# A change to a kernel

A Trainium2 kernel in raw Bass. Each change is traced through the code before it is run; then its result is given, and at the end why.

## The inputs

From the reference program:

~~~python
kernel_name = 'mk_cond_seq_d2_seqx_r4_797be2'
~~~

The reference program's inputs, by name, type and shape:

~~~text
x: float32 [8, 256, 256]
cond_256: float32 [8, 64]
fside_BxS_0: float32 [8, 256]
L0_cond_Wd: float32 [128, 256]
L0_cond_bd: float32 [128]
L0_cond_Wu: float32 [256, 128]
L0_cond_bu: float32 [256]
L0_cond_Wdd: float32 [32768, 64]
L0_cond_bdd: float32 [32768]
L0_cond_Wdu: float32 [32768, 64]
L0_cond_bdu: float32 [32768]
L1_cond_W_t1: float32 [256, 64]
L1_cond_b_t1: float32 [256]
L1_cond_W_t2: float32 [256, 256]
L1_cond_b_t2: float32 [256]
L1_cond_W_c: float32 [1536, 256]
L1_cond_b_c: float32 [1536]
L1_cond_W_qkv: float32 [768, 256]
L1_cond_b_qkv: float32 [768]
L1_cond_W_o: float32 [256, 256]
L1_cond_b_o: float32 [256]
L1_cond_W_f1: float32 [1024, 256]
L1_cond_b_f1: float32 [1024]
L1_cond_W_f2: float32 [256, 1024]
L1_cond_b_f2: float32 [256]
~~~

## The kernel

This version passes the check below. Parts that the changes do not touch are left out, as marked.

~~~python
import concourse.bass as bass
from concourse import mybir
from contextlib import ExitStack
FP32 = mybir.dt.float32
F32R = mybir.dt.float32r
ALU = mybir.AluOpType
ACT = mybir.ActivationFunctionType
AX = mybir.AxisListType
B = 8
P = 256
D = 256
BN = 128
HC = 64
NH, DH = 16, 16
F = 1024
KT = D // 128
TT = P // 128
FT = F // 128
EPS = 1e-5
DELTA_SCALE = 0.1
G, HALF, PP = 2, 2, 4
SET = G * HALF
STK = 3 * DH
MROW = 2 * STK
STACK_DMAS = HALF
STACK_PARTS = ((0, 1, 2), (0, 2, 1))
KH = 2
NCHUNK = 16
CHUNK = 2048
RING = 3
C_BD, C_BT1, C_BT2, C_EMB = 0, 1, 3, 5
C_BC = C_EMB + KT * B
C_BQKV = C_BC + 8 * B
C_BF1 = C_BQKV + 6 * B
C_END = C_BF1 + FT * B
T_G1, T_QB, T_KB, T_VB, T_G2, T_F1 = 0, 2, 4, 6, 8, 10
NPAR = 18
NPAR_A = 6
SM_STEPS = NH // 2 * TT
ST_STEPS = NH
SET_STEPS = ST_STEPS // SET
AHEAD = 2
S_BANKS = 3
B_Q, B_K, B_V = 1, 2, 0
M0, M1 = 3, 4
VAL = 5
X, Y = 6, 7
F1_BANKS = (Y, X, Y, X)
MAX_BANKS = (M0, M1)
MAX_BANKS_0 = (M0, M1, X, Y)
def build(nc, x_tok, x_feat, cols_in, hbd_in, ident_in, base_in, small_w, wc_in, wqkv_in, wf1_in, wdelta_in,
          wf2_in, wo_in, rows_in, bcrow_in, out):
    ctx = ExitStack()
    with ctx:
        def sb(name, shape, dt=FP32):
            return ctx.enter_context(nc.sbuf_tensor(name, shape, dt))
        def sem(name):
            return ctx.enter_context(nc.semaphore(name))
# ... lines 59 to 65 left out
        probs = [ring[:, i, :].rearrange("p (j t q) -> p j t q", j=PP, t=TT) for i in range(2)]
        gelu_f = ring[:, 0, :].rearrange("p (f n) -> p f n", f=FT)
        a2y, h2T_f = [ring[:, 2, i * 512:(i + 1) * 512].rearrange("p (k n) -> p k n", k=KT) for i in (2, 3)]
        x2 = [ring[:, 2, i * 512:(i + 1) * 512].rearrange("p (t n) -> p t n", t=TT) for i in range(2)]
        g_hi = sb("g_hi", [128, FT, P], F32R)
        g_lo = sb("g_lo", [128, FT, P], F32R)
        qk_parts = g_hi[:, :, :].rearrange("p (w h g) n -> p w h g n", w=2, h=2)
        arena = sb("arena", [128, 6656])
        wc = arena[:, 0:3072].rearrange("p (k n) -> p k n", k=KT)
# ... lines 75 to 79 left out
        def tile(at):
            return arena[:, at:at + 512].rearrange("p (t n) -> p t n", t=2)
# ... lines 82 to 127 left out
        PS = ctx.enter_context(nc.psum_tensor("PS", [128, 8, 512], FP32))
        def bank(n):
            return PS[:, n, :]
        qk_scr = nc.dram_tensor("qk_scr", (2, HALF * PP, 3, DH, G * P), FP32).ap()
        a_scr = nc.dram_tensor("a_scr", (B, 2 * D), FP32).ap()
        x1_scr = nc.dram_tensor("x1_scr", (B, P, D), FP32).ap()
        (ld_const, ld_small, ld_wc, ld_wqkv, ld_wf1, ld_x, ld_xT, ld_a12, stored, a_saved) = map(sem, (
            "ld_const", "ld_small", "ld_wc", "ld_wqkv", "ld_wf1", "ld_x", "ld_xT", "ld_a12", "stored", "a_saved"))
        (ld_rows, ld_x2, x1_saved, h1T_f_ready, h2T_f_ready) = map(sem, (
            "ld_rows", "ld_x2", "x1_saved", "h1T_f_ready", "h2T_f_ready"))
        ld_ring = [sem(f"ld_ring{i}") for i in range(RING)]
        (delta_done, delta_copied, deltaT_done, delta_ready) = map(sem, (
            "delta_done", "delta_copied", "deltaT_done", "delta_ready"))
        (pe_cond, act_cond, dve_cond, w_hi, w_lo, init_done, pool_init, ones_set) = map(sem, (
            "pe_cond", "act_cond", "dve_cond", "w_hi", "w_lo", "init_done", "pool_init",
            "ones_set"))
        (xb_ready, wd_ready, pa_ready, pt_ready, down_done, relu_ready, up_done, x1_ready, st1_ready, rs1_ready,
         h1_ready, h1tr_done, h1T_hi, h1T_lo, q_done, q_hi, q_lo, k_done, k_hi, k_lo, v_done, v_ready) = map(sem, (
            "xb_ready", "wd_ready", "pa_ready", "pt_ready", "down_done", "relu_ready", "up_done", "x1_ready",
            "st1_ready", "rs1_ready", "h1_ready", "h1tr_done", "h1T_hi", "h1T_lo", "q_done", "q_hi", "q_lo",
            "k_done", "k_hi", "k_lo", "v_done", "v_ready"))
        (q_saved, k_saved, q_stacked, k_stacked, sm_done, sm_read, mtr_done, negmaxT_ready, m_stacked, st_done,
         exp_done, pv_done, o_copied, otr_done, rden_ready, o_ready, ontr_done, oT_hi, oT_lo, wo_done) = map(sem, (
            "q_saved", "k_saved", "q_stacked", "k_stacked", "sm_done", "sm_read", "mtr_done", "negmaxT_ready",
            "m_stacked", "st_done", "exp_done", "pv_done", "o_copied", "otr_done", "rden_ready", "o_ready",
            "ontr_done", "oT_hi", "oT_lo", "wo_done"))
        (abias_ready, x2base_ready, a1o_ready, x2_ready, st2_ready, rs2_ready, h2_ready, x2b_ready, h2tr_done, h2T_hi,
         h2T_lo, f1_done, gelu_done, g_hi_done, g_lo_done, f2_done, a2y_ready, x3_ready, ve1_ready, ve2_ready,
         bns1_ready, bns2_ready) = map(sem, (
            "abias_ready", "x2base_ready", "a1o_ready", "x2_ready", "st2_ready", "rs2_ready", "h2_ready", "x2b_ready",
            "h2tr_done", "h2T_hi", "h2T_lo", "f1_done", "gelu_done", "g_hi_done", "g_lo_done", "f2_done",
            "a2y_ready", "x3_ready", "ve1_ready", "ve2_ready",
            "bns1_ready", "bns2_ready"))
        def nth(b, n, k):
            return b * n + k
        def real(b):
            return not isinstance(b, int) or 0 <= b < B
        def later(b, n=1):
            return not isinstance(b, int) or b >= n
        def one(b):
            return b.unsqueeze(1).to_broadcast([128, TT, D])
        block = ctx.enter_context(nc.Block())
        @block.sync
        def _(sp):
            def load_chunk(n):
                if n >= RING:
                    if n - RING < NCHUNK:
                        sp.wait_ge(delta_done, n - RING + 1)
                src = wdelta_in[n] if n < NCHUNK else (wf1_in, wf2_in, wo_in)[n - NCHUNK]
                sp.dma_start(ring[:, n % RING, 0:src.shape[1]], src).then_inc(ld_ring[n % RING], 16)
            def load_front(b, par_):
                if later(b):
                    sp.wait_ge(down_done, nth(b, 1, 0))
                sp.dma_start(xT, x_feat[bass.ds(b, 1)].rearrange("o (k p) n -> p (o k) n", p=128)).then_inc(ld_xT, 16)
                if later(b, 2):
                    sp.wait_ge(x1_saved, nth(b - 1, 16, 0))
                    sp.wait_ge(h1_ready, nth(b - 1, 1, 0))
                sp.dma_start(x_in[par_], x_tok[bass.ds(b, 1)].rearrange("o (t p) n -> p (o t) n", p=128))\
                  .then_inc(ld_x, 16)
            def save_x1(b, par_):
                sp.wait_ge(x1_ready, nth(b, 1, 1))
                sp.dma_start(x1_scr[bass.ds(b, 1)].rearrange("o (t p) n -> p (o t) n", p=128), x_in[par_])\
                  .then_inc(x1_saved, 16)
            def store(b, par_):
                sp.wait_ge(x3_ready, nth(b, 1, 1))
                sp.dma_start(out[bass.ds(b, 1)].rearrange("o (t p) n -> p (o t) n", p=128), x2[par_])\
                  .then_inc(stored, 16)
            def load_residual(b, par_):
# ... lines 196 to 199 left out
                if not real(b + 2):
                    sp.wait_ge(x1_saved, nth(b, 16, 16))
                sp.dma_start(x2[par_], x1_scr[bass.ds(b, 1)].rearrange("o (t p) n -> p (o t) n", p=128))\
                  .then_inc(ld_x2, 16)
                sp.dma_start(a12[par_].rearrange("p t n -> p (t n)"),
                             a_scr[bass.ds(b, 1), :].to_broadcast([128, 2 * D])).then_inc(ld_a12, 16)
            def save_qk(b, w, hi, lo, saved, stacked):
                if later(b):
                    sp.wait_ge(stacked, nth(b, STACK_DMAS * 16, 0))
                first, second, last = STACK_PARTS[w]
                sp.wait_ge(hi, nth(b, 1, 1))
                for part in (first, second):
                    sp.dma_start(qk_scr[w, :, part], qk_parts[:, w, 0].rearrange("p g n -> p (g n)").bitcast(FP32))\
                      .then_inc(saved, 16)
                sp.wait_ge(lo, nth(b, 1, 1))
                sp.dma_start(qk_scr[w, :, last], qk_parts[:, w, 1].rearrange("p g n -> p (g n)").bitcast(FP32))\
                  .then_inc(saved, 16)
            def stack(b, w, dst, saved, done):
                sp.wait_ge(saved, nth(b, 48, 48))
                for half in range(HALF):
                    at = half * STK
                    to = dst[at:at + STK, half] if w == 0 else dst[at:at + STK]
                    sp.dma_start(to.rearrange("r j g n -> r j (g n)").bitcast(FP32),
                                 qk_scr[w, half * PP:(half + 1) * PP].rearrange("j part d n -> (part d) j n"))\
                      .then_inc(done, 16)
            def phase1(i, par_):
                if real(i + 2):
                    load_front(i + 2, par_)
                if real(i + 1):
                    save_qk(i + 1, 0, q_hi, q_lo, q_saved, q_stacked)
                if real(i):
                    sp.wait_ge(negmaxT_ready, nth(i, 1, 1))
                    sp.dma_start(q_stack[par_][MROW:MROW + 1].rearrange("o a j g n -> o (a j g) n").bitcast(FP32),
                                 negmaxT[:, :].bitcast(FP32)).then_inc(m_stacked, 16)
                if real(i + 1):
                    save_qk(i + 1, 1, k_hi, k_lo, k_saved, k_stacked)
                    stack(i + 1, 0, q_stack[1 - par_], q_saved, q_stacked)
                    stack(i + 1, 1, k_stack[1 - par_], k_saved, k_stacked)
            def phase2(i, par_):
                if real(i - 2):
                    store(i - 2, par_)
                if real(i):
                    load_residual(i, par_)
                if real(i + 2):
                    save_x1(i + 2, par_)
            sp.dma_start(cols[:, :], cols_in).then_inc(ld_const, 16)
            sp.dma_start(hbd[:, :, :], hbd_in).then_inc(ld_const, 16)
# ... lines 247 to 266 left out
                load_chunk(n)
            sp.wait_ge(dve_cond, 3)
            sp.dma_start(a_scr, a_sb[:, :]).then_inc(a_saved, 16)
            save_x1(0, 0)
            save_qk(0, 0, q_hi, q_lo, q_saved, q_stacked)
            save_qk(0, 1, k_hi, k_lo, k_saved, k_stacked)
            sp.wait_ge(pool_init, 5)
            stack(0, 0, q_stack[0], q_saved, q_stacked)
            stack(0, 1, k_stack[0], k_saved, k_stacked)
            load_front(2, 0)
            save_x1(1, 1)
            save_qk(1, 0, q_hi, q_lo, q_saved, q_stacked)
            save_qk(1, 1, k_hi, k_lo, k_saved, k_stacked)
            stack(1, 0, q_stack[1], q_saved, q_stacked)
            stack(1, 1, k_stack[1], k_saved, k_stacked)
            sp.wait_ge(negmaxT_ready, 1)
            sp.dma_start(q_stack[0][MROW:MROW + 1].rearrange("o a j g n -> o (a j g) n").bitcast(FP32),
                         negmaxT[:, :].bitcast(FP32)).then_inc(m_stacked, 16)
            sp.wait_ge(a_saved, 16)
            sp.wait_ge(w_lo, 4)
# ... lines 287 to 298 left out
        def _(pool):
            def rstd(b, st_ready, mv, ve, ve_ready, rs, rs_ready):
# ... lines 301 to 303 left out
                pool.tensor_tensor(rs[:, :], ve[:, :], neghalf[:, :], ALU.pow).then_inc(rs_ready, 1)
            def biased(b, par_):
                pool.wait_ge(ld_x, nth(b, 16, 16))
                pool.tensor_tensor(x_in[par_], x_in[par_], one(rows[:, 0, :]), ALU.add).then_inc(xb_ready, 1)
            def rstd_front(b):
                rstd(b, st1_ready, mv1, ve1, ve1_ready, rs1, rs1_ready)
            def residual(b, par_):
                if later(b):
                    pool.wait_ge(x2b_ready, nth(b, 1, 0))
                pool.wait_ge(ld_a12, nth(b, 16, 16))
                pool.tensor_tensor(a1bo, a12[par_][:, 0, :], rows[:, 1, :], ALU.mult).then_inc(abias_ready, 1)
                pool.tensor_tensor(a2bf2, a12[par_][:, 1, :], rows[:, 2, :], ALU.mult).then_inc(abias_ready, 1)
                pool.wait_ge(ld_x2, nth(b, 16, 16))
                pool.wait_ge(abias_ready, nth(b, 2, 1))
                pool.tensor_tensor(x2[par_], x2[par_], one(a1bo), ALU.add).then_inc(x2base_ready, 1)
            def residual_end(b, par_):
                rstd(b, st2_ready, mv2, ve2, ve2_ready, rs2, rs2_ready)
                pool.wait_ge(h2_ready, nth(b, 1, 1))
                pool.wait_ge(abias_ready, nth(b, 2, 2))
                pool.tensor_tensor(x2[par_], x2[par_], one(a2bf2), ALU.add).then_inc(x2b_ready, 1)
            def mlp_end(c, par_):
                pool.wait_ge(a2y_ready, nth(c, 1, 1))
                pool.wait_ge(x2b_ready, nth(c, 1, 1))
                pool.tensor_tensor(x2[par_], x2[par_], a2y, ALU.add).then_inc(x3_ready, 1)
            def low(b, lo, whole, hi, ready, lo_ready):
                pool.wait_ge(ready, nth(b, 1, 1))
                pool.tensor_tensor(lo[:, :, :], whole, hi[:, :, :].bitcast(FP32), ALU.subtract).then_inc(lo_ready, 1)
            def phase1(i, par_):
                if real(i - 1):
                    residual(i - 1, 1 - par_)
                if real(i + 2):
                    biased(i + 2, par_)
                if real(i - 1):
                    residual_end(i - 1, 1 - par_)
                    low(i - 1, h2T[1], h2T_f, h2T[0], h2T_f_ready, h2T_lo)
            def phase2(i, par_):
                if real(i - 2):
                    mlp_end(i - 2, par_)
                if real(i + 2):
                    rstd_front(i + 2)
                    low(i + 2, h1T[1], h1T_f, h1T[0], h1T_f_ready, h1T_lo)
            pool.memset(neghalf[:, :], -0.5).then_inc(pool_init, 1)
            pool.memset(scrap[:, :], 0.0).then_inc(pool_init, 1)
            pool.memset(eps[:, :], EPS).then_inc(pool_init, 1)
            for i in range(2):
                pool.memset(q_stack[i][:, :, :, :, :].bitcast(FP32), 0.0).then_inc(pool_init, 1)
            pool.wait_ge(ld_rows, 16)
            pool.wait_ge(pool_init, 5)
            biased(0, 0)
            biased(1, 1)
            rstd_front(0)
            rstd_front(1)
            low(0, h1T[1], h1T_f, h1T[0], h1T_f_ready, h1T_lo)
            low(1, h1T[1], h1T_f, h1T[0], h1T_f_ready, h1T_lo)
            for n, w in enumerate((wf1, wf2, wo)):
                size = w[0].shape[1] * w[0].shape[2]
                pool.wait_ge(w_hi, 2 + n)
                pool.tensor_tensor(w[1][:, :, :].rearrange("p k n -> p (k n)"), ring[:, (NCHUNK + n) % RING, 0:size],
                                   w[0][:, :, :].rearrange("p k n -> p (k n)").bitcast(FP32), ALU.subtract)\
                    .then_inc(w_lo, 1)
            biased(2, 0)
            phase2(0, 0)
            phase1(1, 1)
            phase2(1, 1)
            with pool.Fori(2, B - 3, 2) as j:
                for u in range(2):
                    phase1(j + u, u)
                    phase2(j + u, u)
            for i in range(B - 2, B + 2):
                phase1(i, i % 2)
                phase2(i, i % 2)
        @block.scalar
        def _(act):
            def relu(b, at):
                act.wait_ge(down_done, nth(b, 1, 1))
                if isinstance(b, int) and b == 1:
                    act.wait_ge(up_done, 1)
                act.activation(downT, PS[:, at, 0:P], ACT.Relu, bias=cols[:, C_BD:C_BD + 1]).then_inc(relu_ready, 1)
# ... lines 382 to 386 left out
            def h1T_high(b, at):
                act.wait_ge(h1tr_done, nth(b, 1, 1))
                act.wait_ge(pa_ready, nth(b, 1, 1))
                tiles(h1T[0], at, ACT.Copy, lambda f: par_a[:, T_G1 + f:T_G1 + f + 1], scale=True).then_inc(h1T_hi, 1)
            def h1T_whole(b, at):
                tiles(h1T_f, at, ACT.Copy, lambda f: par_a[:, T_G1 + f:T_G1 + f + 1], scale=True)\
                    .then_inc(h1T_f_ready, 1)
            def h2T_high(b, par_):
                act.wait_ge(h2tr_done, nth(b, 1, 1))
                for out_, done in ((h2T[0], h2T_hi), (h2T_f, h2T_f_ready)):
                    tiles(out_, Y, ACT.Copy, lambda f: par_t[par_][:, T_G2 - NPAR_A + f:T_G2 - NPAR_A + f + 1],
                          scale=True).then_inc(done, 1)
            def q_high(b):
                act.wait_ge(q_done, nth(b, 1, 1))
                if later(b):
                    act.wait_ge(q_saved, nth(b, 48, 0))
                tiles(qk_parts[:, 0, 0], B_Q, ACT.Identity, lambda f: par_a[:, T_QB + f:T_QB + f + 1]).then_inc(q_hi, 1)
            def k_high(b):
                act.wait_ge(k_done, nth(b, 1, 1))
                if later(b):
                    act.wait_ge(k_saved, nth(b, 48, 0))
                tiles(qk_parts[:, 1, 0], B_K, ACT.Identity, lambda f: par_a[:, T_KB + f:T_KB + f + 1]).then_inc(k_hi, 1)
            def copy_v(b, par_):
                act.wait_ge(v_done, nth(b, 1, 1))
                for t in range(TT):
                    last = act.activation(v_aug[par_][:, t, :, 0:DH],
                                          PS[:, B_V, t * D:(t + 1) * D].rearrange("p (h n) -> p h n", n=DH), ACT.Copy)
                last.then_inc(v_ready, 1)
            def copy_negmax(i):
                act.wait_ge(mtr_done, nth(i, 1, 1))
                if later(i):
                    act.wait_ge(m_stacked, nth(i, 16, 0))
                act.activation(negmaxT[:, :], PS[0:NH, X, 0:P], ACT.Copy).then_inc(negmaxT_ready, 1)
            def copy_o(i, pair_):
                act.wait_ge(pv_done, nth(i, SET, 2 * pair_ + 2))
                act.activation(o_aug[:, 2 * pair_:2 * pair_ + 2, :].rearrange("p s n -> p (s n)"), bank(VAL), ACT.Copy)\
                   .then_inc(o_copied, 1)
            def table(func):
                act.activation(scrap[:, 1:2], scrap[:, 0:1], func)
            def phase1(i, par_):
                b, a, c = i + 1, i - 1, i - 2
                if real(b):
                    q_high(b)
                if real(a):
                    copy_o(a, 1)
                if real(i):
                    copy_negmax(i)
                if real(c):
                    table(ACT.Gelu_apprx_tanh)
                if real(b):
                    k_high(b)
                    copy_v(b, 1 - par_)
                if real(a):
                    act.wait_ge(ontr_done, nth(a, 1, 1))
                    act.wait_ge(pt_ready, nth(a, 1, 1))
                    tiles(oT[0], M0, ACT.Identity, lambda f: par_t[1 - par_][:, f:f + 1]).then_inc(oT_hi, 1)
                if real(c):
                    for m in range(4):
                        act.wait_ge(f1_done, nth(c, 4, m + 1))
                        for f in range(2):
                            col = T_F1 - NPAR_A + 2 * m + f
                            last = act.activation(gelu_f[:, 2 * m + f, :], PS[:, F1_BANKS[m], f * P:(f + 1) * P],
                                                  ACT.Gelu_apprx_tanh, bias=par_t[par_][:, col:col + 1])
                        last.then_inc(gelu_done, 1)
                    if real(i):
                        table(ACT.Exp)
                if real(a):
                    h2T_high(a, 1 - par_)
            def phase2(i, par_):
                a, c = i - 1, i - 2
                if not real(i):
                    return
                if real(c):
                    act.wait_ge(g_lo_done, nth(c, 4, 4))
                for n in range(ST_STEPS):
                    s, j = n // SET_STEPS, n % SET_STEPS
                    act.wait_ge(st_done, nth(i, ST_STEPS, n + 1))
                    if s >= 2 and j == 0:
                        act.wait_ge(pv_done, nth(i, SET, s - 1))
                    act.activation(probs[s % 2][:, j].rearrange("p t q -> p (t q)"), bank(n % S_BANKS), ACT.Exp,
                                   scale=DH ** -0.5).then_inc(exp_done, 1)
                    if n == 0 and real(i + 2):
                        relu(i + 2, X)
                    if n == 11:
                        copy_o(i, 0)
                    if n == 10 and real(i + 2):
                        h1T_high(i + 2, X)
                    if n == 11 and real(i + 2):
                        h1T_whole(i + 2, X)
            def copy_delta(n):
                act.wait_ge(delta_done, 2 * n + 2)
                if n >= 2:
                    act.wait_ge(deltaT_done, n - 1)
                act.activation(dtmp[:, n % 2, :], bank(n % 2), ACT.Copy).then_inc(delta_copied, 1)
            def weights_high(n, w):
                act.wait_ge(ld_ring[n % RING], 16 * (n // RING + 1))
                size = w[0].shape[1] * w[0].shape[2]
                act.activation(w[0][:, :, :].rearrange("p k n -> p (k n)"), ring[:, n % RING, 0:size], ACT.Copy)\
                   .then_inc(w_hi, 1)
            act.wait_ge(ld_const, 16 * 4)
# ... lines 487 to 495 left out
            act.wait_ge(ld_wqkv, 16)
            act.activation(wqkv[0][:, :, :], wqkv_f, ACT.Copy).then_inc(w_hi, 1)
            for n in range(2, NCHUNK // 2):
                copy_delta(n)
                if n == 5:
                    relu(0, X)
            relu(1, Y)
            h1T_high(0, X)
            h1T_whole(0, X)
            q_high(0)
            k_high(0)
            copy_v(0, 0)
            h1T_high(1, Y)
            h1T_whole(1, Y)
            weights_high(NCHUNK, wf1)
            q_high(1)
            k_high(1)
            copy_v(1, 1)
            weights_high(NCHUNK + 1, wf2)
            weights_high(NCHUNK + 2, wo)
            copy_negmax(0)
            act.wait_ge(pool_init, 5)
            act.wait_ge(w_lo, 4)
            phase2(0, 0)
            phase1(1, 1)
            phase2(1, 1)
            with act.Fori(2, B - 3, 2) as j:
                for u in range(2):
# ... lines 524 to 529 left out
        def _(dve):
            def cut(lo, x, hi):
                return dve.tensor_tensor(lo, x, hi.bitcast(FP32), ALU.subtract)
            def stats(b, x, ready, bn, bn_ready, mv, st_ready):
                dve.wait_ge(ready, nth(b, 1, 1))
                for t in range(TT):
                    last = dve.bn_stats(bn[:, t, :], x[:, t, :])
                last.then_inc(bn_ready, 1)
                dve.wait_ge(init_done, 1)
                dve.wait_ge(bn_ready, nth(b, 1, 1))
                for t in range(TT):
                    last = dve.bn_aggr(mv[:, t, :], bn[:, t, :])
                last.then_inc(st_ready, 1)
            def normalise(b, h, x, mv, rs, rs_ready, h_ready):
                dve.wait_ge(rs_ready, nth(b, 1, 1))
                for t in range(TT):
                    last = dve.tensor_scalar(h[:, t, :], x[:, t, :], mv[:, t, 0:1], rs[:, t:t + 1],
                                             ALU.subtract, ALU.mult)
                last.then_inc(h_ready, 1)
            def low_part(b, hi_ready, lo_ready, lo, hi, at, column, op):
                dve.wait_ge(hi_ready, nth(b, 1, 1))
                for f in range(KT):
                    last = dve.scalar_tensor_tensor(lo[:, f, :], PS[:, at, f * P:(f + 1) * P], column(f),
                                                    hi[:, f, :].bitcast(FP32), op, ALU.subtract)
                last.then_inc(lo_ready, 1)
            def adapter_down(b):
                if later(b):
                    dve.wait_ge(down_done, nth(b, 1, 0))
                dve.tensor_copy(wd_cur, w_ad[:, bass.ds(b, 1), 0:D].rearrange("p o (k n) -> p (o k) n", k=KT))\
                   .then_inc(wd_ready, 1)
            def parameters_a(b):
                if later(b):
                    dve.wait_ge(k_hi, nth(b, 1, 0))
                    dve.wait_ge(k_lo, nth(b, 1, 0))
                dve.tensor_copy(par_a[:, :], par[:, bass.ds(b, 1), 0:NPAR_A].rearrange("p o n -> p (o n)"))\
                   .then_inc(pa_ready, 1)
            def x1_sum(b, par_, at):
                dve.wait_ge(up_done, nth(b, 1, 1))
                dve.wait_ge(xb_ready, nth(b, 1, 1))
                dve.tensor_tensor(x_in[par_], bank(at).rearrange("p (t n) -> p t n", t=TT), x_in[par_], ALU.add)\
                   .then_inc(x1_ready, 1)
            def stats1(b, par_):
                stats(b, x_in[par_], x1_ready, bn1, bns1_ready, mv1, st1_ready)
            def norm1(b, par_):
                if later(b):
                    dve.wait_ge(h1tr_done, nth(b, 1, 0))
                normalise(b, h1, x_in[par_], mv1, rs1, rs1_ready, h1_ready)
            def q_low(b):
                low_part(b, q_hi, q_lo, qk_parts[:, 0, 1], qk_parts[:, 0, 0], B_Q,
                         lambda f: par_a[:, T_QB + f:T_QB + f + 1], ALU.add)
            def k_low(b):
                low_part(b, k_hi, k_lo, qk_parts[:, 1, 1], qk_parts[:, 1, 0], B_K,
                         lambda f: par_a[:, T_KB + f:T_KB + f + 1], ALU.add)
            def o_divided(a, par_):
                dve.wait_ge(otr_done, nth(a, 1, 1))
                o4 = PS[:, M0:M0 + 2, :].rearrange("p t (h n) -> p t h n", n=32)
                dve.reciprocal(rden[:, :, :], o4[:, :, :, DH]).then_inc(rden_ready, 1)
                dve.wait_ge(rden_ready, nth(a, 1, 1))
                for t in range(TT):
                    last = dve.tensor_tensor(o_tok[:, t, :].rearrange("p (h n) -> p h n", n=DH), o4[:, t, :, 0:DH],
                                             rden[:, t, :].unsqueeze(2).to_broadcast([128, NH, DH]), ALU.mult)
                last.then_inc(o_ready, 1)
            def residual(a, par_):
                dve.wait_ge(wo_done, nth(a, 1, 1))
                dve.wait_ge(x2base_ready, nth(a, 1, 1))
                dve.tensor_tensor(h2, bank(M1).rearrange("p (t n) -> p t n", t=TT), one(a12[par_][:, 0, :]), ALU.mult)\
                   .then_inc(a1o_ready, 1)
                dve.wait_ge(a1o_ready, nth(a, 1, 1))
                dve.tensor_tensor(x2[par_], x2[par_], h2, ALU.add).then_inc(x2_ready, 1)
            def gelu_cut(c, m):
                dve.wait_ge(gelu_done, nth(c, 4, m + 1))
                two = slice(2 * m, 2 * m + 2)
                dve.tensor_copy(g_hi[:, two, :], gelu_f[:, two, :]).then_inc(g_hi_done, 1)
                dve.wait_ge(g_hi_done, nth(c, 4, m + 1))
                cut(g_lo[:, two, :], gelu_f[:, two, :], g_hi[:, two, :]).then_inc(g_lo_done, 1)
            def mlp_end(c, par_):
                dve.wait_ge(f2_done, nth(c, 1, 1))
                if later(c):
                    dve.wait_ge(x3_ready, nth(c, 1, 0))
                dve.tensor_tensor(a2y, bank(VAL).rearrange("p (t n) -> p t n", t=TT), one(a12[par_][:, 1, :]), ALU.mult)\
                   .then_inc(a2y_ready, 1)
            def phase1(i, par_):
                b, a, c = i + 1, i - 1, i - 2
                if real(b):
                    q_low(b)
                if real(a):
                    if later(a, 2):
                        dve.wait_ge(gelu_done, nth(a - 1, 4, 0))
                    dve.tensor_copy(par_t[1 - par_][:, :], par[:, bass.ds(a, 1), NPAR_A:NPAR].rearrange("p o n -> p (o n)"))\
                       .then_inc(pt_ready, 1)
                if real(a):
                    o_divided(a, 1 - par_)
                if real(b):
                    k_low(b)
                if real(a):
                    low_part(a, oT_hi, oT_lo, oT[1], oT[0], M0, lambda f: par_t[1 - par_][:, f:f + 1], ALU.add)
                if real(c):
                    if real(b):
                        dve.wait_ge(q_saved, nth(b, 48, 48))
                    gelu_cut(c, 0)
                if real(a):
                    residual(a, 1 - par_)
                if real(c):
                    gelu_cut(c, 1)
                if real(a):
                    stats(a, x2[1 - par_], x2_ready, bn2, bns2_ready, mv2, st2_ready)
                if real(c):
                    if real(b):
                        dve.wait_ge(k_saved, nth(b, 48, 48))
                    gelu_cut(c, 2)
                if real(a):
                    normalise(a, h2, x2[1 - par_], mv2, rs2, rs2_ready, h2_ready)
                if real(c):
                    gelu_cut(c, 3)
                if real(i + 2):
                    adapter_down(i + 2)
                    parameters_a(i + 2)
                if real(b):
                    for n in range(AHEAD):
                        row_max(b, n)
            def row_max(b, n, banks=MAX_BANKS):
                s, t, j = n // 4, n // 2 % 2, 2 * (n % 2)
                g, half = s // HALF, s % HALF
                at = half * PP * G + j * G + g
                dve.wait_ge(sm_done, nth(b, SM_STEPS, n + 1))
                dve.tensor_reduce(negmax[:, t, at:at + G + 1:G], bank(banks[n % len(banks)]).rearrange("p (j n) -> p j n", j=2),
                                  AX.X, ALU.max, negate=True).then_inc(sm_read, 1)
            def phase2(i, par_):
                a, c = i - 1, i - 2
                if real(c):
                    mlp_end(c, par_)
                for n in range(AHEAD, SM_STEPS):
                    if real(i + 1):
                        row_max(i + 1, n)
                    if real(i + 2):
                        if n == 6:
                            x1_sum(i + 2, par_, X)
                        if n == 7:
                            stats1(i + 2, par_)
                        if n == 9:
                            norm1(i + 2, par_)
            for i in range(2):
                dve.memset(k_stack[i][MROW:MROW + 1].bitcast(FP32), 1.0).then_inc(ones_set, 1)
            dve.wait_ge(ld_const, 16 * 4)
            dve.wait_ge(pe_cond, 2)
            for f in range(KT):
                last = dve.scalar_tensor_tensor(z2[:, f, :], PS[:, VAL, f * B:(f + 1) * B], cols[:, C_BT2 + f:C_BT2 + f + 1],
                                                cols[:, C_EMB + f * B:C_EMB + (f + 1) * B], ALU.add, ALU.add)
            last.then_inc(dve_cond, 1)
            def add_delta(n):
# ... lines 680 to 714 left out
            dve.wait_ge(delta_ready, 4)
            adapter_down(0)
            for n in range(4, NCHUNK // 2):
                add_delta(n)
                if n == 6:
                    adapter_down(1)
            x1_sum(0, 0, X)
            stats1(0, 0)
            norm1(0, 0)
            x1_sum(1, 1, Y)
            stats1(1, 1)
            norm1(1, 1)
            q_low(0)
            k_low(0)
            parameters_a(1)
            q_low(1)
            k_low(1)
            dve.wait_ge(pe_cond, 6)
            dve.tensor_tensor(par[:, :, T_F1:T_F1 + FT].rearrange("p b c -> p c b"),
                              PS[:, VAL, 0:FT * B].rearrange("p (c b) -> p c b", b=B),
                              cols[:, C_BF1:C_BF1 + FT * B].rearrange("p (c b) -> p c b", b=B), ALU.add).then_inc(dve_cond, 1)
            for n in range(SM_STEPS):
                row_max(0, n, MAX_BANKS_0)
            adapter_down(2)
            parameters_a(2)
            dve.wait_ge(dve_cond, 5)
            for n in range(AHEAD):
                row_max(1, n)
            phase2(0, 0)
            phase1(1, 1)
            phase2(1, 1)
            with dve.Fori(2, B - 3, 2) as j:
                for u in range(2):
# ... lines 748 to 753 left out
        def _(pe):
            def three(out, terms, first=True, last=True, **kw):
                n = len(terms)
                for i, (lhs, rhs) in enumerate(terms):
                    for a, c in ((0, 0), (0, 1), (1, 0)):
                        m = pe.matmul(out, lhs[a], rhs[c], start=first and i == 0 and a == c == 0,
                                      stop=last and i == n - 1 and a == 1, **kw)
                return m
            def pair(x, *at):
                return [p[at] for p in x]
            full = slice(None)
            def down(b, at):
                pe.wait_ge(ld_xT, nth(b, 16, 16))
                pe.wait_ge(wd_ready, nth(b, 1, 1))
                for k in range(KT):
                    m = pe.matmul(PS[:, at, 0:P], wd_cur[:, k, :], xT[:, k, :], start=k == 0, stop=k == KT - 1)
                m.then_inc(down_done, 1)
            def up(b, at):
                pe.wait_ge(relu_ready, nth(b, 1, 1))
                for t in range(TT):
                    m = pe.matmul(PS[:, at, t * D:(t + 1) * D], downT[:, t * 128:(t + 1) * 128],
                                  w_ad[:, bass.ds(b, 1), D:2 * D].rearrange("p o n -> p (o n)"), start=True, stop=True)
                m.then_inc(up_done, 1)
# ... lines 777 to 782 left out
            def h1_transpose(b, at):
                pe.wait_ge(h1_ready, nth(b, 1, 1))
                transpose4(bank(at), h1).then_inc(h1tr_done, 1)
            def h2_transpose(a):
                pe.wait_ge(h2_ready, nth(a, 1, 1))
                transpose4(bank(Y), h2).then_inc(h2tr_done, 1)
            def project_tile(w, at, g):
                c = slice((w * G + g) * 128, (w * G + g + 1) * 128)
                return three(PS[:, at, g * P:(g + 1) * P],
                             [(pair(wqkv, full, k, c), pair(h1T, full, k, full)) for k in range(KT)])
            def project_q():
                project_tile(0, B_Q, 0)
                project_tile(0, B_Q, 1).then_inc(q_done, 1)
            def project_k(between=None):
                project_tile(1, B_K, 0)
                if between is not None:
                    o_transpose(between)
                project_tile(1, B_K, 1).then_inc(k_done, 1)
            def project_v():
                for t in range(TT):
                    c = slice(t * 128, (t + 1) * 128)
                    m = three(PS[:, B_V, t * D:(t + 1) * D],
                              [(pair(h1T, full, k, c), pair(wqkv, full, k, slice(2 * D, 3 * D))) for k in range(KT)])
                m.then_inc(v_done, 1)
            def negmax_transpose(i):
                pe.wait_ge(sm_read, nth(i, SM_STEPS, SM_STEPS))
                for t in range(TT):
                    m = pe.transpose(PS[0:NH, X, t * 128:(t + 1) * 128], negmax[:, t, :], ident[:, :])
                m.then_inc(mtr_done, 1)
            def o_transpose(a):
                pe.wait_ge(o_copied, nth(a, 2, 2))
                for t in range(TT):
                    for s in range(SET):
                        m = pe.transpose(PS[:, M0 + t, s * 128:(s + 1) * 128], o_aug[:, s, t * 128:(t + 1) * 128],
                                         ident[:, :])
                m.then_inc(otr_done, 1)
            def o_back(a):
                pe.wait_ge(o_ready, nth(a, 1, 1))
                transpose4(bank(M0), o_tok).then_inc(ontr_done, 1)
# ... lines 822 to 829 left out
            def mlp_in(c, m4):
                if m4 == 0:
                    pe.wait_ge(h2T_hi, nth(c, 1, 1))
                    pe.wait_ge(h2T_lo, nth(c, 1, 1))
                elif m4 >= 2:
                    pe.wait_ge(gelu_done, nth(c, 4, m4 - 1))
                for f in range(2):
                    col = slice((2 * m4 + f) * 128, (2 * m4 + f + 1) * 128)
                    m = three(PS[:, F1_BANKS[m4], f * P:(f + 1) * P],
                              [(pair(wf1, full, k, col), pair(h2T, full, k, full)) for k in range(KT)])
                m.then_inc(f1_done, 1)
# ... lines 841 to 855 left out
            def max_step(b, par_, n, banks=MAX_BANKS):
                s, t, j = n // 4, n // 2 % 2, 2 * (n % 2)
                g, half = s // HALF, s % HALF
                if n == 0:
                    pe.wait_ge(q_stacked, nth(b, STACK_DMAS * 16, STACK_DMAS * 16))
                    pe.wait_ge(k_stacked, nth(b, STACK_DMAS * 16, STACK_DMAS * 16))
                if n == 1 and later(b, 2):
                    pe.wait_ge(a1o_ready, nth(b - 2, 1, 1))
                if n >= len(banks):
                    pe.wait_ge(sm_read, nth(b, SM_STEPS, n - len(banks) + 1))
                for p in range(2):
                    m = pe.matmul(PS[:, banks[n % len(banks)], p * P:(p + 1) * P],
                                  q_stack[par_][0:MROW, half, j + p, g, t * 128:(t + 1) * 128],
                                  k_stack[par_][0:MROW, j + p, g, :], start=True, stop=True)
                m.then_inc(sm_done, 1)
            def score_step(b, par_, n):
                s, j = n // SET_STEPS, n % SET_STEPS
                g, half = s // HALF, s % HALF
                if n >= S_BANKS:
                    pe.wait_ge(exp_done, nth(b, ST_STEPS, n - S_BANKS + 1))
                for t in range(TT):
                    m = pe.matmul(PS[:, n % S_BANKS, t * P:(t + 1) * P],
                                  k_stack[par_][0:MROW + 1, j, g, t * 128:(t + 1) * 128],
                                  q_stack[par_][0:MROW + 1, half, j, g, :], start=True, stop=True)
                m.then_inc(st_done, 1)
# ... lines 881 to 891 left out
            def phase1(i, par_):
                b, a, c = i + 1, i - 1, i - 2
                if real(b):
                    pe.wait_ge(h1T_hi, nth(b, 1, 1))
                    pe.wait_ge(h1T_lo, nth(b, 1, 1))
                    pe.wait_ge(exp_done, nth(a, ST_STEPS, ST_STEPS - 2))
                    project_q()
                if real(a):
                    values(a, 1 - par_, SET - 1, 0)
                    values(a, 1 - par_, SET - 1, 1)
                if real(i):
                    negmax_transpose(i)
                if real(b):
                    project_k(between=a)
                    project_v()
                elif real(a):
                    o_transpose(a)
                if real(a):
                    o_back(a)
                if real(c):
                    mlp_in(c, 0)
                if real(c):
                    if real(i):
                        pe.wait_ge(negmaxT_ready, nth(i, 1, 1))
                    mlp_in(c, 1)
                if real(a):
                    project_o(a)
                if real(c):
                    mlp_in(c, 2)
                    mlp_in(c, 3)
                    mlp_out(c, a, b, par_)
                else:
                    if real(a):
                        h2_transpose(a)
                    if real(b):
                        for n in range(AHEAD):
                            max_step(b, 1 - par_, n)
            def phase2(i, par_):
                a, c = i - 1, i - 2
                if not real(i):
                    if real(a):
                        pe.wait_ge(a2y_ready, nth(c, 1, 1))
                    return
                if real(i + 1):
                    pe.wait_ge(q_lo, nth(i + 1, 1, 1))
                    pe.wait_ge(k_lo, nth(i + 1, 1, 1))
                    pe.wait_ge(v_ready, nth(i + 1, 1, 1))
                pe.wait_ge(m_stacked, nth(i, 16, 16))
                for n in range(ST_STEPS):
                    score_step(i, par_, n)
                    if real(i + 1) and n + AHEAD < SM_STEPS:
                        max_step(i + 1, 1 - par_, n + AHEAD)
                    if n == 0 and real(i + 2):
                        down(i + 2, X)
                    if n == 3 and real(i + 2):
                        up(i + 2, X)
                    if n == 9 and real(i + 2):
                        h1_transpose(i + 2, X)
                    s, t = (n - 5) // SET_STEPS, (n - 5) % SET_STEPS / 2
                    if n >= 5 and t in (0, 1):
                        if n == 5 and real(c):
                            pe.wait_ge(a2y_ready, nth(c, 1, 1))
                        values(i, par_, s, int(t))
            def delta_chunk(n):
                b2, half = n // 2, n % 2
                pe.wait_ge(ld_ring[n % RING], 16 * (n // RING + 1))
                if half == 0 and b2 >= 2:
                    pe.wait_ge(delta_copied, b2 - 1)
                data = ring[:, n % RING, :].rearrange("p (k j n) -> p k j n", k=KH, j=2)
# ... lines 961 to 1004 left out
            for n in range(3, NCHUNK // 2):
# ... lines 1006 to 1008 left out
                if n == 5:
                    down(0, X)
            delta_transpose(NCHUNK // 2 - 1)
            down(1, Y)
            pe.wait_ge(delta_ready, NCHUNK // 2)
            up(0, X)
            up(1, Y)
            h1_transpose(0, X)
            pe.wait_ge(h1T_hi, 1)
# ... lines 1018 to 1025 left out
            columns(VAL, 8, wf1_f, mod[:, 6:8, :]).then_inc(pe_cond, 1)
            pe.wait_ge(h1T_hi, 2)
            pe.wait_ge(h1T_lo, 2)
            pe.wait_ge(q_lo, 1)
            pe.wait_ge(k_lo, 1)
            pe.wait_ge(v_ready, 1)
            project_q()
            project_k()
            project_v()
            for n in range(SM_STEPS):
                max_step(0, 0, n, MAX_BANKS_0)
            negmax_transpose(0)
            pe.wait_ge(ones_set, 2)
            pe.wait_ge(dve_cond, 5)
            for n in range(AHEAD):
                max_step(1, 1, n)
            phase2(0, 0)
            pe.wait_ge(w_lo, 4)
            phase1(1, 1)
            phase2(1, 1)
            with pe.Fori(2, B - 3, 2) as j:
# ... lines 1047 to 1052 left out
def kernel(x, cond_256, fside_BxS_0, L0_cond_Wd, L0_cond_bd, L0_cond_Wu, L0_cond_bu, L0_cond_Wdd, L0_cond_bdd,
# ... lines 1054 to 1065 left out
    def by_tile(w):
        return w.reshape(-1, 128, w.shape[1]).transpose(1, 0, 2)
    def column(v, repeat=1):
        return np.repeat(v.reshape(-1, 128).T, repeat, axis=1)
# ... lines 1070 to 1078 left out
    def down_columns(w):
        return w.reshape(BN, KT, 128, -1).transpose(2, 1, 0, 3).reshape(128, 2 * 128, -1)
    def up_columns(w):
        return w.reshape(D, BN, -1).transpose(1, 0, 2)
# ... lines 1083 to 1096 left out
    args = {k: nc.dram_tensor(k, v.shape, mybir.dt.from_np(v.dtype), kind="ExternalInput").ap()
            for k, v in arrays.items()}
    args["out"] = nc.dram_tensor("out", (B, P, D), FP32, kind="ExternalOutput").ap()
# ... lines 1100 to 1103 left out
~~~

## The check

Each version is built for the chip and then run in the instruction-level simulator with its race detector on. The run must end, and the outputs must be finite and agree with the reference within bounds. A version can fail by a data race, a semaphore race, a deadlock, NaN or inf, wrong values, a read of memory that it has not written, or a refusal by the build. The simulator fills memory that was never written with NaN and refuses most reads of bytes that still belong to an earlier tile.

## Change 1, to the kernel above

~~~diff
--- before.py
+++ after.py
@@ -42,6 +42,7 @@
 AHEAD = 2
 S_BANKS = 3
 B_Q, B_K, B_V = 1, 2, 0
+B_F = B_Q
 M0, M1 = 3, 4
 VAL = 5
 X, Y = 6, 7
@@ -329,10 +330,12 @@
                 pool.wait_ge(ready, nth(b, 1, 1))
                 pool.tensor_tensor(lo[:, :, :], whole, hi[:, :, :].bitcast(FP32), ALU.subtract).then_inc(lo_ready, 1)
             def phase1(i, par_):
+                if real(i + 2):
+                    biased(i + 2, par_)
                 if real(i - 1):
                     residual(i - 1, 1 - par_)
                 if real(i + 2):
-                    biased(i + 2, par_)
+                    rstd_front(i + 2)
                 if real(i - 1):
                     residual_end(i - 1, 1 - par_)
                     low(i - 1, h2T[1], h2T_f, h2T[0], h2T_f_ready, h2T_lo)
@@ -340,7 +343,6 @@
                 if real(i - 2):
                     mlp_end(i - 2, par_)
                 if real(i + 2):
-                    rstd_front(i + 2)
                     low(i + 2, h1T[1], h1T_f, h1T[0], h1T_f_ready, h1T_lo)
             pool.memset(neghalf[:, :], -0.5).then_inc(pool_init, 1)
             pool.memset(scrap[:, :], 0.0).then_inc(pool_init, 1)
@@ -362,6 +364,7 @@
                                    w[0][:, :, :].rearrange("p k n -> p (k n)").bitcast(FP32), ALU.subtract)\
                     .then_inc(w_lo, 1)
             biased(2, 0)
+            rstd_front(2)
             phase2(0, 0)
             phase1(1, 1)
             phase2(1, 1)
@@ -436,6 +439,8 @@
                 if real(b):
                     k_high(b)
                     copy_v(b, 1 - par_)
+                if real(i + 2):
+                    relu(i + 2, B_F)
                 if real(a):
                     act.wait_ge(ontr_done, nth(a, 1, 1))
                     act.wait_ge(pt_ready, nth(a, 1, 1))
@@ -448,6 +453,13 @@
                             last = act.activation(gelu_f[:, 2 * m + f, :], PS[:, F1_BANKS[m], f * P:(f + 1) * P],
                                                   ACT.Gelu_apprx_tanh, bias=par_t[par_][:, col:col + 1])
                         last.then_inc(gelu_done, 1)
+                        two = slice(2 * m, 2 * m + 2)
+                        if m == 0 and real(b):
+                            act.wait_ge(q_saved, nth(b, 48, 48))
+                        if m == 2 and real(b):
+                            act.wait_ge(k_saved, nth(b, 48, 48))
+                        act.wait_ge(gelu_done, nth(c, 4, m + 1))
+                        act.activation(g_hi[:, two, :], gelu_f[:, two, :], ACT.Copy).then_inc(g_hi_done, 1)
                     if real(i):
                         table(ACT.Exp)
                 if real(a):
@@ -465,13 +477,11 @@
                         act.wait_ge(pv_done, nth(i, SET, s - 1))
                     act.activation(probs[s % 2][:, j].rearrange("p t q -> p (t q)"), bank(n % S_BANKS), ACT.Exp,
                                    scale=DH ** -0.5).then_inc(exp_done, 1)
-                    if n == 0 and real(i + 2):
-                        relu(i + 2, X)
                     if n == 11:
                         copy_o(i, 0)
-                    if n == 10 and real(i + 2):
+                    if n == 2 and real(i + 2):
                         h1T_high(i + 2, X)
-                    if n == 11 and real(i + 2):
+                    if n == 5 and real(i + 2):
                         h1T_whole(i + 2, X)
             def copy_delta(n):
                 act.wait_ge(delta_done, 2 * n + 2)
@@ -511,6 +521,7 @@
             q_high(1)
             k_high(1)
             copy_v(1, 1)
+            relu(2, B_F)
             weights_high(NCHUNK + 1, wf2)
             weights_high(NCHUNK + 2, wo)
             copy_negmax(0)
@@ -597,9 +608,7 @@
                 dve.wait_ge(a1o_ready, nth(a, 1, 1))
                 dve.tensor_tensor(x2[par_], x2[par_], h2, ALU.add).then_inc(x2_ready, 1)
             def gelu_cut(c, m):
-                dve.wait_ge(gelu_done, nth(c, 4, m + 1))
                 two = slice(2 * m, 2 * m + 2)
-                dve.tensor_copy(g_hi[:, two, :], gelu_f[:, two, :]).then_inc(g_hi_done, 1)
                 dve.wait_ge(g_hi_done, nth(c, 4, m + 1))
                 cut(g_lo[:, two, :], gelu_f[:, two, :], g_hi[:, two, :]).then_inc(g_lo_done, 1)
             def mlp_end(c, par_):
@@ -610,6 +619,8 @@
                    .then_inc(a2y_ready, 1)
             def phase1(i, par_):
                 b, a, c = i + 1, i - 1, i - 2
+                if real(i + 2):
+                    adapter_down(i + 2)
                 if real(b):
                     q_low(b)
                 if real(a):
@@ -617,32 +628,32 @@
                         dve.wait_ge(gelu_done, nth(a - 1, 4, 0))
                     dve.tensor_copy(par_t[1 - par_][:, :], par[:, bass.ds(a, 1), NPAR_A:NPAR].rearrange("p o n -> p (o n)"))\
                        .then_inc(pt_ready, 1)
-                if real(a):
                     o_divided(a, 1 - par_)
                 if real(b):
                     k_low(b)
                 if real(a):
                     low_part(a, oT_hi, oT_lo, oT[1], oT[0], M0, lambda f: par_t[1 - par_][:, f:f + 1], ALU.add)
+                if real(i + 2):
+                    x1_sum(i + 2, par_, B_F)
                 if real(c):
-                    if real(b):
-                        dve.wait_ge(q_saved, nth(b, 48, 48))
                     gelu_cut(c, 0)
+                if real(i + 2):
+                    stats1(i + 2, par_)
                 if real(a):
                     residual(a, 1 - par_)
                 if real(c):
                     gelu_cut(c, 1)
+                if real(i + 2):
+                    norm1(i + 2, par_)
                 if real(a):
                     stats(a, x2[1 - par_], x2_ready, bn2, bns2_ready, mv2, st2_ready)
                 if real(c):
-                    if real(b):
-                        dve.wait_ge(k_saved, nth(b, 48, 48))
                     gelu_cut(c, 2)
                 if real(a):
                     normalise(a, h2, x2[1 - par_], mv2, rs2, rs2_ready, h2_ready)
                 if real(c):
                     gelu_cut(c, 3)
                 if real(i + 2):
-                    adapter_down(i + 2)
                     parameters_a(i + 2)
                 if real(b):
                     for n in range(AHEAD):
@@ -661,13 +672,6 @@
                 for n in range(AHEAD, SM_STEPS):
                     if real(i + 1):
                         row_max(i + 1, n)
-                    if real(i + 2):
-                        if n == 6:
-                            x1_sum(i + 2, par_, X)
-                        if n == 7:
-                            stats1(i + 2, par_)
-                        if n == 9:
-                            norm1(i + 2, par_)
             for i in range(2):
                 dve.memset(k_stack[i][MROW:MROW + 1].bitcast(FP32), 1.0).then_inc(ones_set, 1)
             dve.wait_ge(ld_const, 16 * 4)
@@ -733,9 +737,15 @@
             dve.tensor_tensor(par[:, :, T_F1:T_F1 + FT].rearrange("p b c -> p c b"),
                               PS[:, VAL, 0:FT * B].rearrange("p (c b) -> p c b", b=B),
                               cols[:, C_BF1:C_BF1 + FT * B].rearrange("p (c b) -> p c b", b=B), ALU.add).then_inc(dve_cond, 1)
+            adapter_down(2)
             for n in range(SM_STEPS):
                 row_max(0, n, MAX_BANKS_0)
-            adapter_down(2)
+                if n == 5:
+                    x1_sum(2, 0, B_F)
+                if n == 6:
+                    stats1(2, 0)
+                if n == 8:
+                    norm1(2, 0)
             parameters_a(2)
             dve.wait_ge(dve_cond, 5)
             for n in range(AHEAD):
@@ -906,10 +916,15 @@
                     project_v()
                 elif real(a):
                     o_transpose(a)
+                if real(i + 2):
+                    pe.wait_ge(q_lo, nth(b, 1, 1))
+                    down(i + 2, B_F)
                 if real(a):
                     o_back(a)
                 if real(c):
                     mlp_in(c, 0)
+                if real(i + 2):
+                    up(i + 2, B_F)
                 if real(c):
                     if real(i):
                         pe.wait_ge(negmaxT_ready, nth(i, 1, 1))
@@ -936,16 +951,14 @@
                     pe.wait_ge(q_lo, nth(i + 1, 1, 1))
                     pe.wait_ge(k_lo, nth(i + 1, 1, 1))
                     pe.wait_ge(v_ready, nth(i + 1, 1, 1))
+                if real(i + 2):
+                    pe.wait_ge(x1_ready, nth(i + 2, 1, 1))
                 pe.wait_ge(m_stacked, nth(i, 16, 16))
                 for n in range(ST_STEPS):
                     score_step(i, par_, n)
                     if real(i + 1) and n + AHEAD < SM_STEPS:
                         max_step(i + 1, 1 - par_, n + AHEAD)
-                    if n == 0 and real(i + 2):
-                        down(i + 2, X)
-                    if n == 3 and real(i + 2):
-                        up(i + 2, X)
-                    if n == 9 and real(i + 2):
+                    if n == 1 and real(i + 2):
                         h1_transpose(i + 2, X)
                     s, t = (n - 5) // SET_STEPS, (n - 5) % SET_STEPS / 2
                     if n >= 5 and t in (0, 1):
@@ -1032,8 +1045,12 @@
             project_q()
             project_k()
             project_v()
+            pe.wait_ge(q_lo, 2)
+            down(2, B_F)
             for n in range(SM_STEPS):
                 max_step(0, 0, n, MAX_BANKS_0)
+                if n == 1:
+                    up(2, B_F)
             negmax_transpose(0)
             pe.wait_ge(ones_set, 2)
             pe.wait_ge(dve_cond, 5)
~~~

### Trace

1. The hunks, in order.
- Constant `B_F = B_Q`, so bank 1.
- Pool phase1: `biased(i + 2)` goes first and `rstd_front(i + 2)` moves in from phase2 (x_in, mv1, rs1). The prologue gains `rstd_front(2)`.
- ACT phase1: `relu(i + 2, B_F)` after `copy_v`, and g_hi copies with waits on q_saved, k_saved and gelu_done.
- ACT phase2: relu removed, h1T_high at n=2, h1T_whole at n=5. The prologue gains `relu(2, B_F)`.
- DVE: gelu_cut loses its g_hi copy and gelu_done wait. phase1 opens with adapter_down and gains x1_sum, stats1 and norm1, while the q_saved/k_saved waits leave. phase2 loses the three front calls. The prologue interleaves them for b=2.
- PE: down and up move to phase1 in bank 1. phase2 gains an x1_ready wait and does h1_transpose at n=1. The prologue gains down(2) and up(2).

2. Bank 1 on entry to down. project_q(b) writes bank 1, ACT q_high reads it, and q_low reads it after q_hi. Could down overwrite a pending read? PE does `pe.wait_ge(q_lo, nth(b, 1, 1))`: at i=1, b=2, the value is 3. q_low(2) gives the third increment and itself waited for q_hi 3. Both readers are finished. At i=5, b=6, the value is 7, the same chain.

3. Bank 1 from down to the scores. relu waits down_done i+3; up waits relu_ready i+3, then writes 512 columns; x1_sum waits up_done i+3 and increments x1_ready. Score step n=1 writes bank 1, and PE first waits x1_ready i+3. For i=6 and 7 no front exists; for i=6 bank 1 was last read by q_low(7), which phase2(6) waits for. The bank groups open one after another, each with start=True, so has_written clearing harms no open sum.

4. Bank X. h1_transpose now writes X at n=1, where down(i+2, X) used to write at n=0. Earlier X users are the negmax transpose, closed by m_stacked 16(i+1) (the DMA follows negmaxT_ready), and the second and fourth GELU tiles. The order of that last read against phase2 runs through mlp_out, whose lines are left out; the printed ACT and DVE order makes g_lo_done 4 follow it. The next X write, negmax_transpose(i+1), follows PE's wait on h1T_lo(i+2), which follows h1T_whole's read.

5. downT and wd_cur. adapter_down(i+2) waits down_done i+2, so down(i+1) no longer reads wd_cur. relu(i+2) waits down_done i+3; down(i+2) is issued after up(i+1), and the Trainium skill's TensorE page states that matmuls complete in program order, so downT is free. Whether these tiles share arena bytes with others is in lines left out.

6. g_hi on ACT. Its bytes are qk_parts: m=0,1 cover q, m=2,3 cover k. Could the copy overwrite an unsaved part? ACT waits q_saved 48(b+1) before m=0 and k_saved 48(b+1) before m=2; each full count needs all three saves, the last after lo. At i=2, b=3, that is 192. For i=7, b=8 is absent, but b=7 was awaited at i=6. The old g_hi data was read by mlp_out(c-1), and f1_done(c) comes from later matmuls on PE.

7. Reading gelu_f. The ACT copy waits gelu_done 4c+m+1, closing the same-engine read after write. DVE cut waits g_hi_done 4c+m+1, reached only after that wait, so gelu_f and g_hi are both complete. g_lo's old reader is closed through the same f1_done chain. phase2's exp over ring 0 still waits g_lo_done 4c+4. An ACT Copy into F32R is the form weights_high already uses.

8. Does ACT's wait for k_saved close a cycle? SP needs negmaxT_ready(i), earlier on ACT in phase1, then k_hi, also earlier, and k_lo. DVE k_low follows only o_divided, which needs otr_done, which needs copy_o(a,1), earlier on ACT. No edge returns to the gelu loop.

9. Does the new front close a cycle in phase1, trip i=2?
- PE: down(4) needs wd_ready 5 (DVE's first call), ld_xT 80 and q_lo 4.
- ACT: relu(4), then oT_hi.
- PE: o_back, mlp_in(0,0), up(4).
- DVE: x1_sum(4) needs up_done 5 and xb_ready 5; Pool's first call supplies the latter.
- stats1 feeds rstd_front. Pool reaches that after residual(1), which needs only loads and x2b_ready 1, and DVE residual(1) needs x2base_ready from that earlier Pool call.
- norm1(4) then needs rs1_ready 5 and h1tr_done 4, from phase2(1).
- residual_end follows rstd_front on Pool, and stats(a) follows norm1 on DVE, the same order on both engines.
The chain runs forward. SP's load_front(4) needs down_done 4, x1_saved 48 and h1_ready 3, all earlier. load_residual's first lines are left out.

10. First trip, i=1: c is absent, so up(3) directly follows o_back and gelu_cut is skipped; x1_sum, stats1 and norm1 still run. At i=6, i+2=8 drops every front call on all engines together.

11. Prologue. PE waits q_lo 2, then down(2) with wd_ready 3 from adapter_down(2), placed before row_max. load_front(2) on SP needs down_done 2, x1_saved 16 and h1_ready 1, all earlier. ACT relu(2) precedes weights_high 17 and 18. Pool biased(2) waits for those via w_hi 4, and DVE x1_sum at n=5 waits xb_ready 3. Does that block ACT? relu(2) depends only on PE down(2), so no. PE's up(2) after max_step 1 needs relu_ready 3. rstd_front(2) takes st1_ready 3 after n=6 and feeds norm1 at n=8. phase2(0) needs x1_ready 3, met.

12. x_in, h1, h1T and par_a. The x_in[par] reload waits for x1_saved and h1_ready of item b-2. norm1 waits h1tr_done i+2 before overwriting h1. h1T(i+2) is written after h1tr_done, issued after projection b. h1T_f at n=5: its Pool reader for b finished before h1T_lo(b), which PE awaited. parameters_a still waits k_hi and k_lo i+2, after which no reader of the old par_a remains; h1T_high waits pa_ready i+3. mv1 and rs1 overwrites follow norm1(i+1) on DVE, with st1_ready carrying that to Pool.

13. Weighing. No printed line leaves an access unordered or a wait unmet. The riskiest access is the front sharing bank 1 with the scores, closed by the q_lo wait before down and the x1_ready wait before phase2. What remains open is aliasing of h1, h1T_f, wd_cur and downT in the unseen arena lines, since their live ranges moved. The forecast is a pass.

Verdict before the run: it passes the check (chance of passing: 85 in 100).

### Result

The version failed with a semaphore race.

~~~text
SemaphoreRace: SP (I-159) waits for semaphore $112 x1_saved >= 32, which can be met by SP (I-129) (incremented it to 32) and also by SP (I-155) (incremented it to 48): on hardware the wait may pass after either.
~~~

## Trying a fix

SP waits for `x1_saved >= 32`, but both a DMA that raised it to 32 and one that raised it to 48 can meet the wait. By the counts these are `save_x1(1, 1)`, `save_x1(2, 0)` and the wait in `load_front(3)`. SP issues the third save in `phase2(0)`, before that wait in `phase1(1)`, so its increment must follow the second save's. Formerly `x1_sum(2)` stood at n=6 of DVE's `phase2(0)`, behind `row_max(1, ...)`, and so behind `stack(1)`, issued after `save_x1(1, 1)`; that likely supplied the order. Moving it to the prologue behind `row_max(0, 5)` removes that. `load_front(2)` precedes `save_x1(1, 1)` and cannot replace it. A repair must complete earlier saves before another is issued. A wait inside `save_x1` covers every call and keeps the early front.

~~~diff
--- before.py
+++ after.py
@@ -187,4 +187,6 @@
                   .then_inc(ld_x, 16)
             def save_x1(b, par_):
+                if later(b):
+                    sp.wait_ge(x1_saved, nth(b, 16, 0))
                 sp.wait_ge(x1_ready, nth(b, 1, 1))
                 sp.dma_start(x1_scr[bass.ds(b, 1)].rearrange("o (t p) n -> p (o t) n", p=128), x_in[par_])\
~~~

Before item b is saved, exactly b saves exist and total 16b, so the added wait is met by DMAs already issued and cannot be overshot. The increment to 48 then follows the increment to 32, and later saves follow the same rule. It depends only on SP's earlier transfers, so it brings no visible cycle. The remaining risk is another lost order or an arena overlap, in left-out lines, that this race hid; a pass is more likely. Chance of passing: 77 in 100.

The patched version passed the check.

The pass confirms that ordering the saves removes the reported race; the patched version was not run on a chip. The patch cures the fault and keeps the early front, but gives up any overlap of successive saves. "A repair must complete earlier saves before another is issued" is too strong: with one semaphore for each parity of the item, save 2 could be in flight beside save 1 and could not fill the count for which `load_front(3)` waits (not run). SP's calls of `phase2(0)` and `phase1(1)` stand in left-out lines; that save 2 comes between save 1 and the wait is read from the numbers in the message. The accepted former order was called "likely", without a separate test.

## Why change 1 failed

The rule that decides the case is the one for a wait for at least a count, where each increment is a DMA's 16: an increment that it did not count is safe only when ordered after the wait or after the increments that it counted. The Trainium skill's DMA page gives the reason: with two DMAs in flight on one semaphore, early engine increments of the later can fill the count. Before the change, x1_ready 3 also stood behind PE's waits for q_stacked 64 and m_stacked 16, whose DMAs SP issues after save 1; that chain is likely what protected these lines. On a chip the wait in `load_front(3)` could then pass before save 1 has landed. `load_residual(1)` has no printed wait of its own for x1_saved, since item 3 is real; its first lines are left out. The reload of x_in[1] is ordered behind save 1's read only where both use the same ring.

The trace in hindsight. Step 9 fell short: "SP's load_front(4) needs down_done 4, x1_saved 48 and h1_ready 3, all earlier". The values are right and are reached, but it did not ask which DMAs could supply them. Step 12 went wrong with "The x_in[par] reload waits for x1_saved and h1_ready of item b-2", taking the count for proof that that save had finished.

Listing SP's x1_saved events in issue order would have shown a save issued ahead of a wait that does not count it. The next question, what now holds save 2 until save 1 has landed, finds no printed wait for `stack(1)` ahead of save 2, since step 11 itself placed x1_sum for b=2 at n=5 of the item 0 row maxima. The patched version answers it inside `save_x1`.

Step 8's "k_low follows only o_divided" is also false: `adapter_down(i + 2)` and `q_low(b)` precede it on DVE. The waits there point backwards, so no cycle follows. Step 13's "No printed line leaves an access unordered or a wait unmet" falls short as well: the printed wait for x1_saved 32 is met, but it does not ensure that save 1 is complete.

To carry over. When a change produces data earlier that a DMA then stores, list every DMA that increments the store's semaphore. For each wait on it, check that every increment that the wait does not count is ordered after the wait, or after the increments that it counts.
